# Hand-scheduled five-engine Bass kernel for a gated block: selective-scan cross-attention branch plus top-8-of-32 MoE FFN, pipelined across the four samples

A Trainium2 kernel in raw Bass, reviewed for correctness before it was run.

## The reference

~~~python
import numpy as np
import jax
import jax.numpy as jnp
def _softmax(x, axis=-1):
    return jax.nn.softmax(x, axis=axis)
def _gelu(x):
    return jax.nn.gelu(x, approximate=True)
def _silu(x):
    return jax.nn.silu(x)
def _sigmoid(x):
    return jax.nn.sigmoid(x)
def _layernorm(x, axis=-1, eps=1e-05):
    m = jnp.mean(x, axis=axis, keepdims=True)
    v = jnp.var(x, axis=axis, keepdims=True)
    return (x - m) / jnp.sqrt(v + eps)
def _scatter_add(tgt, idx, src, axis=0):
    return tgt.at[idx].add(src)
def _segment_sum(src, seg, n):
    return jax.ops.segment_sum(src, seg, n)
kernel_name = 'mk_flamingo_gated_d1_seqx_r8_43eec0'
def setup_inputs(seed: int=0):
    np.random.seed(seed)
    _w = jnp.asarray
    def _rec_inputs():
        import jax
        import jax.numpy as jnp
        _rk = jax.random.key(seed)
        x = 2.818e-05 + 1 * jax.random.normal(jax.random.fold_in(_rk, 1), (4, 256, 256), jnp.float32)
        _lenS = 256 - jax.random.randint(jax.random.fold_in(_rk, 7), (4,), 0, max(1, 256 // 4) + 1, jnp.int32)
        _lenS2 = 256 - jax.random.randint(jax.random.fold_in(_rk, 8), (4,), 0, max(1, 256 // 4) + 1, jnp.int32)
        _ctx_1024P = jax.random.normal(jax.random.fold_in(_rk, 11), (4, 16, 128), jnp.float32)
        _ctx_1024c = jax.random.dirichlet(jax.random.fold_in(_rk, 511), 0.3 * jnp.ones((16,), jnp.float32), (4, 256))
        _ctx_1024t = jnp.einsum('bsk,bkd->bsd', _ctx_1024c, _ctx_1024P)
        _ctx_1024t = _ctx_1024t * jax.lax.rsqrt(jnp.mean(jnp.square(_ctx_1024t)) + 1e-12) * 0.953939
        ctx_1024 = 7.22013e-05 + 1.00017 * (_ctx_1024t + 0.3 * jax.random.normal(jax.random.fold_in(_rk, 611), (4, 256, 128), jnp.float32))
        _g = jax.random.normal(jax.random.fold_in(_rk, 9001), (2, 1), jnp.float32)
        _g = jnp.sign(_g) * jnp.maximum(jnp.abs(_g), 1.0) + (_g == 0) * 1.0
        g_xattn = _g[0]
        g_ffn = _g[1]
        return (x, ctx_1024, g_xattn, g_ffn)
    x, ctx_1024, g_xattn, g_ffn = _rec_inputs()
    def _L0_xattn_setup():
        import jax, jax.numpy as jnp
        import numpy as np
        B_, L_, D_MODEL = (4, 256, 128)
        D_STATE, D_CONV, EXPAND = (16, 4, 2)
        D_INNER = EXPAND * D_MODEL
        DT_RANK = (D_MODEL + 15) // 16
        def silu(x):
            return x * jax.nn.sigmoid(x)
        key = jax.random.key(seed)
        ks = jax.random.split(key, 10)
        f32 = jnp.float32
        hidden_states = jax.random.normal(ks[0], (B_, L_, D_MODEL), dtype=f32)
        z = jax.random.normal(ks[1], (B_, D_INNER, L_), dtype=f32)
        in_proj_w = jax.random.normal(ks[2], (D_INNER, D_MODEL), dtype=f32) * 0.02
        conv_w = jax.random.normal(ks[3], (D_INNER, 1, D_CONV), dtype=f32) * 0.1
        conv_b = jax.random.normal(ks[4], (D_INNER,), dtype=f32) * 0.02
        x_proj_w = jax.random.normal(ks[5], (DT_RANK + 2 * D_STATE, D_INNER), dtype=f32) * 0.02
        dt_proj_w = jax.random.uniform(ks[6], (D_INNER, DT_RANK), dtype=f32, minval=-DT_RANK ** (-0.5), maxval=DT_RANK ** (-0.5))
        dt = jnp.exp(jax.random.uniform(ks[7], (D_INNER,), dtype=f32, minval=np.log(0.001), maxval=np.log(0.1)))
        dt_proj_b = jnp.log(jnp.expm1(dt))
        A_log = jnp.log(jnp.broadcast_to(jnp.arange(1, D_STATE + 1, dtype=f32), (D_INNER, D_STATE)))
        D = jnp.ones((D_INNER,), f32)
        return {'hidden_states': hidden_states, 'z': z, 'in_proj_w': in_proj_w, 'conv_w': conv_w, 'conv_b': conv_b, 'x_proj_w': x_proj_w, 'dt_proj_w': dt_proj_w, 'dt_proj_b': dt_proj_b, 'A_log': A_log, 'D': D}
    _L0_xattn_all = _L0_xattn_setup()
    _L0_xattn_in = {k: v for k, v in _L0_xattn_all.items() if k in ('in_proj_w', 'conv_w', 'conv_b', 'x_proj_w', 'dt_proj_w', 'dt_proj_b', 'A_log', 'D')}
    del _L0_xattn_all
    def _L0_ffn_setup():
        import jax, jax.numpy as jnp
        import numpy as np
        TOP_K = 8
        def _masked_routing(router_logits):
            T, E = router_logits.shape
            sel_w, sel_e = jax.lax.top_k(router_logits, TOP_K)
            sel_w = jax.nn.softmax(sel_w.astype(jnp.float32), axis=1)
            rows = jnp.arange(T)[:, None]
            masked = jnp.zeros((T, E), dtype=jnp.float32).at[rows, sel_e].set(sel_w)
            count = jnp.zeros((E,), dtype=jnp.int32).at[sel_e.reshape(-1)].add(1)
            return (masked, count)
        key = jax.random.key(seed)
        k1, k2, k3, k4, k5 = jax.random.split(key, 5)
        B, S, H, E, I = (1, 256, 256, 32, 96)
        return {'hidden_states': jax.random.normal(k1, (B, S, H), dtype=jnp.float32), 'gate_w': jax.random.normal(k2, (E, H), dtype=jnp.float32) * H ** (-0.5), 'w_gate_proj': jax.random.normal(k3, (E, I, H), dtype=jnp.float32) * H ** (-0.5), 'w_up_proj': jax.random.normal(k4, (E, I, H), dtype=jnp.float32) * H ** (-0.5), 'w_down_proj': jax.random.normal(k5, (E, H, I), dtype=jnp.float32) * I ** (-0.5)}
    _L0_ffn_all = _L0_ffn_setup()
    _L0_ffn_in = {k: v for k, v in _L0_ffn_all.items() if k in ('gate_w', 'w_gate_proj', 'w_up_proj', 'w_down_proj')}
    del _L0_ffn_all
    return {'x': x, 'ctx_1024': ctx_1024, 'g_xattn': g_xattn, 'g_ffn': g_ffn, 'L0_xattn_in_proj_w': _L0_xattn_in['in_proj_w'], 'L0_xattn_conv_w': _L0_xattn_in['conv_w'], 'L0_xattn_conv_b': _L0_xattn_in['conv_b'], 'L0_xattn_x_proj_w': _L0_xattn_in['x_proj_w'], 'L0_xattn_dt_proj_w': _L0_xattn_in['dt_proj_w'], 'L0_xattn_dt_proj_b': _L0_xattn_in['dt_proj_b'], 'L0_xattn_A_log': _L0_xattn_in['A_log'], 'L0_xattn_D': _L0_xattn_in['D'], 'L0_ffn_gate_w': _L0_ffn_in['gate_w'], 'L0_ffn_w_gate_proj': _L0_ffn_in['w_gate_proj'], 'L0_ffn_w_up_proj': _L0_ffn_in['w_up_proj'], 'L0_ffn_w_down_proj': _L0_ffn_in['w_down_proj']}
def reference(x, ctx_1024, g_xattn, g_ffn, L0_xattn_in_proj_w, L0_xattn_conv_w, L0_xattn_conv_b, L0_xattn_x_proj_w, L0_xattn_dt_proj_w, L0_xattn_dt_proj_b, L0_xattn_A_log, L0_xattn_D, L0_ffn_gate_w, L0_ffn_w_gate_proj, L0_ffn_w_up_proj, L0_ffn_w_down_proj):
    import jax
    import jax.numpy as jnp
    def _L0_xattn_ref(hidden_states, z, in_proj_w, conv_w, conv_b, x_proj_w, dt_proj_w, dt_proj_b, A_log, D):
        import jax, jax.numpy as jnp
        import numpy as np
        B_, L_, D_MODEL = (4, 256, 128)
        D_STATE, D_CONV, EXPAND = (16, 4, 2)
        D_INNER = EXPAND * D_MODEL
        DT_RANK = (D_MODEL + 15) // 16
        def silu(x):
            return x * jax.nn.sigmoid(x)
        Bsz, L, _ = hidden_states.shape
        d_inner, _, d_conv = conv_w.shape
        dt_rank = dt_proj_w.shape[1]
        d_state = A_log.shape[1]
        x = jnp.einsum('bld,ed->bel', hidden_states, in_proj_w)
        xc = jax.lax.conv_general_dilated(x, conv_w, window_strides=(1,), padding=[(d_conv - 1, 0)], feature_group_count=d_inner, dimension_numbers=('NCH', 'OIH', 'NCH'))
        x = silu(xc + conv_b[None, :, None])
        x_dbl = jnp.einsum('bdl,ed->bel', x, x_proj_w)
        dt_low, Bm, Cm = jnp.split(x_dbl, [dt_rank, dt_rank + d_state], axis=1)
        dt = jnp.einsum('brl,dr->bdl', dt_low, dt_proj_w)
        dt = jax.nn.softplus(dt + dt_proj_b[None, :, None])
        A = -jnp.exp(A_log)
        dt_t = jnp.moveaxis(dt, -1, 0)
        B_t = jnp.moveaxis(Bm, -1, 0)
        C_t = jnp.moveaxis(Cm, -1, 0)
        u_t = jnp.moveaxis(x, -1, 0)
        def step(state, inp):
            d, b, c, u = inp
            dA = jnp.exp(d[..., None] * A)
            state = state * dA + (d * u)[..., None] * b[:, None, :]
            y = jnp.einsum('bdn,bn->bd', state, c)
            return (state, y)
        state0 = jnp.zeros((Bsz, d_inner, d_state), x.dtype)
        _, ys = jax.lax.scan(step, state0, (dt_t, B_t, C_t, u_t))
        y = jnp.moveaxis(ys, 0, 2)
        y = y + D[None, :, None] * x
        y = y * silu(z)
        return jnp.swapaxes(y, 1, 2)
    def _L0_ffn_ref(hidden_states, gate_w, w_gate_proj, w_up_proj, w_down_proj):
        import jax, jax.numpy as jnp
        import numpy as np
        TOP_K = 8
        def _masked_routing(router_logits):
            T, E = router_logits.shape
            sel_w, sel_e = jax.lax.top_k(router_logits, TOP_K)
            sel_w = jax.nn.softmax(sel_w.astype(jnp.float32), axis=1)
            rows = jnp.arange(T)[:, None]
            masked = jnp.zeros((T, E), dtype=jnp.float32).at[rows, sel_e].set(sel_w)
            count = jnp.zeros((E,), dtype=jnp.int32).at[sel_e.reshape(-1)].add(1)
            return (masked, count)
        B, S, H = hidden_states.shape
        x = hidden_states.reshape(-1, H)
        router_logits = x @ gate_w.T
        masked_w, _count = _masked_routing(router_logits)
        g = jnp.einsum('th,eih->tei', x, w_gate_proj)
        u = jnp.einsum('th,eih->tei', x, w_up_proj)
        h = jax.nn.silu(g) * u
        h = h * masked_w[:, :, None]
        out = jnp.einsum('tei,ehi->th', h, w_down_proj)
        return out.reshape(B, S, H)
    x = x + jnp.tanh(g_xattn[0]) * _L0_xattn_ref(ctx_1024, _layernorm(x, axis=-1), L0_xattn_in_proj_w, L0_xattn_conv_w, L0_xattn_conv_b, L0_xattn_x_proj_w, L0_xattn_dt_proj_w, L0_xattn_dt_proj_b, L0_xattn_A_log, L0_xattn_D)
    x = x + jnp.tanh(g_ffn[0]) * _L0_ffn_ref(_layernorm(x, axis=-1), L0_ffn_gate_w, L0_ffn_w_gate_proj, L0_ffn_w_up_proj, L0_ffn_w_down_proj)
    return x
_drawn_inputs = setup_inputs
def setup_inputs(seed=0):
    import zlib
    import numpy as np
    out = dict(_drawn_inputs(seed))
    spreads = {'L0_xattn_D': (1.0, 0.6)}
    factors = {'ctx_1024': 4.004,
     'L0_xattn_in_proj_w': 3.955,
     'L0_xattn_conv_w': 3.94,
     'L0_xattn_conv_b': 6.547,
     'L0_xattn_x_proj_w': 8.0,
     'L0_xattn_dt_proj_w': 8.0,
     'L0_xattn_dt_proj_b': 8.0,
     'L0_xattn_A_log': 8.0,
     'L0_ffn_gate_w': 8.0,
     'L0_ffn_w_gate_proj': 8.0,
     'L0_ffn_w_up_proj': 8.0,
     'L0_ffn_w_down_proj': 8.0}
    for name, (base, spread) in spreads.items():
        noise = np.random.default_rng([zlib.crc32(name.encode()), seed]).standard_normal(out[name].shape)
        drawn = base * np.exp(spread * noise) if base else spread * noise
        out[name] = jnp.asarray(drawn.astype(out[name].dtype))
    for name, factor in factors.items():
        out[name] = (out[name] * factor).astype(out[name].dtype)
    return out
~~~

## The kernel

A first version; none has passed the check yet.

The kernel computes the whole block in raw Bass, with every semaphore placed by hand. It projects, convolves and gates all four samples once, scans state pairs with DVE `tensor_tensor_scan`, and sums the states into PSUM through identity matmuls. While sample b scans, the PE, ACT and DVE also run the expert FFN of sample b-1. Gate and up weights are split into fp16 high and low parts. The B/C rows and routing weights are split into three bf16 parts, so that fast matmuls keep near-fp32 accuracy.

~~~python
from contextlib import ExitStack
import concourse.bass as bass
from concourse import mybir
F32 = mybir.dt.float32
F16 = mybir.dt.float16
BF16 = mybir.dt.bfloat16
ALU = mybir.AluOpType
ACT = mybir.ActivationFunctionType
P = 128
B = 4
L = 256
DM = 128
H = 2
NS = 16
TAPS = 4
RANK = 8
E = 32
TOP = 8
UNITS = 96
M = E * UNITS // P
HL = H * L
PARTS = 3 * 32
STEPS = NS // 2
BODIES = 4
SPB = STEPS // BODIES
PAIRS = M // 2
PPB = PAIRS // BODIES
CHUNKS = 8
CT = M // CHUNKS
EPS = 1e-5
XSCALE = 256.0
WSCALE = 64.0
CREDIT = 2
SPLITS = 5
UNSCALE = 1.0 / (XSCALE * WSCALE)
ACT_A, ACT_XP, ACT_TC, ACT_TZ, ACT_DTL, ACT_HI, ACT_ABS, ACT_EXP, ACT_LN = 2, 6, 7, 8, 9, 10, 14, 15, 16
DVE_VAR1, DVE_XC, DVE_ZH, DVE_U, DVE_BC, DVE_W1, DVE_SETUP = 24, 32, 41, 42, 47, 48, 52
PE_LOW, PE_BC, PE_DT = 5, 6, 7
COLS = {}
_at = 0
for _name, _n in (("conv_w", H * TAPS), ("conv_b", H), ("dt_b", H), ("D", H), ("A_log", H * NS),
                  ("xw_bc", H * PARTS), ("xw_dt", H * RANK), ("gate", H * E), ("g", 2),
                  ("in_w", H * P), ("ident", P)):
    COLS[_name] = (_at, _at + _n)
    _at += _n
NPACK = _at
def build(nc, ctx_t, x, packed, dt_w, sel, esel, w_gu, w_dn, out):
    with ExitStack() as stack:
        def sb(name, shape, dt=F32):
            return stack.enter_context(nc.sbuf_tensor(name, shape, dt))
        def sem(name):
            return stack.enter_context(nc.semaphore(name))
        pk = sb("pk", [P, NPACK])
        ctxT = sb("ctxT", [P, B * L])
        xs = sb("xs", [P, B, 2, L])
        dtw = sb("dtw", [RANK, H * P])
        selT = sb("selT", [PARTS, 32], BF16)
        eselT = sb("eselT", [PARTS, M * P], BF16)
        stage = sb("stage", [P, 2, CT * 4 * P])
        whi = sb("whi", [P, M, 4, P], F16)
        wlo = sb("wlo", [P, M, 4, P], F16)
        wd = sb("wd", [P, M, L])
        xp = sb("xp", [P, B, H, TAPS - 1 + L])
        xc = sb("xc", [P, B, H, L])
        x2 = sb("x2", [P, 2, L])
        sz = sb("sz", [P, B, H, L])
        u = sb("u", [P, B, H, L])
        dt = sb("dt", [P, B, H, L])
        du = xc
        bc = sb("bc", [PARTS, B, L], BF16)
        dA = sb("dA", [P, 2, 2, H, L])
        tmp = dA[:, :, :, :, :].rearrange("p i k h l -> p (i k) h l")
        bcr = ctxT[0:PARTS, :].rearrange("p (b l) -> p b l", b=B)
        dtl = tmp[0:RANK, :, 0, :]
        Aneg = sb("Aneg", [P, H * NS])
        cwh = sb("cwh", [P, H * TAPS])
        cbh = sb("cbh", [P, H])
        diagD = sb("diagD", [P, H, P])
        tg = sb("tg", [P, 2])
        st1 = sb("st1", [P, B * H, 6])
        mv1 = sb("mv1", [P, B * H, 2])
        half_pow = sb("half_pow", [P, B * H])
        rs1 = sb("rs1", [P, B * H])
        X = sb("X", [P, 2, 2, H, L])
        Pr = sb("Pr", [P, 2, 2, H, L])
        Sm = sb("Sm", [P, 2, HL])
        yz = sb("yz", [P, H, L])
        st2 = sb("st2", [P, 2, 6])
        mv2 = sb("mv2", [P, 2, 2])
        rs2 = sb("rs2", [P, 2])
        xn = sb("xn", [P, 2, L])
        xnT = sb("xnT", [P, 2, L])
        xhi = sb("xhi", [P, 2, L], F16)
        xlo = sb("xlo", [P, 2, L], F16)
        lg = sb("lg", [P, 2, E])
        mx8 = sb("mx8", [P, 2, 8])
        nmx = sb("nmx", [P, 2])
        rep = sb("rep", [P, 2, E])
        ex = sb("ex", [P, 2, E])
        em = sb("em", [P, 2, E])
        den = sb("den", [P, 2])
        rden = sb("rden", [P, 2])
        w3 = sb("w3", [P, 2, 3, E])
        ws = sb("ws", [PARTS, L], BF16)
        wsr = sb("wsr", [PARTS, L])
        zeros = sb("zeros", [P, 2 * L], BF16)
        Tt = sb("Tt", [P, 2 * L])
        At = sb("At", [P, 2 * L])
        xp_flat = xp[:, :, :, :].rearrange("p b h l -> p (b h l)")
        Ct = xp_flat[:, 0:2 * L]
        Ht = xp_flat[:, 2 * L:(1 + PPB) * 2 * L].rearrange("p (q i t) -> p q i t", q=PPB, i=2)
        ob = sb("ob", [P, 2, L])
        def col(name, a=0, n=None):
            lo, hi = COLS[name]
            return pk[:, lo + a:(hi if n is None else lo + a + n)]
        ident = col("ident")
        ps = stack.enter_context(nc.psum_tensor("ps", [P, 8, 2 * L], F32))
        pj = ps[:, 0:4, :].rearrange("p b (h l) -> p b h l", h=H)
        pbc = ps[0:PARTS, 4:6, :].rearrange("p a (b l) -> p (a b) l", b=2)
        plow = ps[0:RANK, 6:8, :].rearrange("p a (b l) -> p (a b) l", b=2)
        Y = ps[:, 0, :]
        Yh = Y.rearrange("p (h l) -> p h l", h=H)
        LG = ps[:, 0, 0:2 * E].rearrange("p (t e) -> p t e", t=2)
        Bp = ps[:, 1, :].rearrange("p (k l) -> p k l", k=2)
        Cp = ps[:, 2, :].rearrange("p (k l) -> p k l", k=2)
        G, U, W = (ps[:, n, :] for n in (3, 4, 5))
        O = ps[:, 6, :]
        Oh = O.rearrange("p (i f) -> p i f", i=2)
        TW = ps[0:PARTS, 7, 0:L]
        T = ps[:, 7, :].rearrange("p (i f) -> p i f", i=2)
        packed_in = sem("packed_in")
        ctx_in = sem("ctx_in")
        x_in = sem("x_in")
        dtw_in = sem("dtw_in")
        sel_in = sem("sel_in")
        esel_in = sem("esel_in")
        wd_in = sem("wd_in")
        gu_in = [sem("gu_in0"), sem("gu_in1")]
        gu_hi = sem("gu_hi")
        gu_scaled = sem("gu_scaled")
        gu_lo = sem("gu_lo")
        dve_set = sem("dve_set")
        act_set = sem("act_set")
        pool_set = sem("pool_set")
        pe_set = sem("pe_set")
        dA_ready = sem("dA_ready")
        dA_free = sem("dA_free")
        b_ready = sem("b_ready")
        c_ready = sem("c_ready")
        dbu_done = sem("dbu_done")
        state_done = sem("state_done")
        prod_done = sem("prod_done")
        pair_done = sem("pair_done")
        y_done = sem("y_done")
        yz_ready = sem("yz_ready")
        yT_ready = sem("yT_ready")
        x2_ready = sem("x2_ready")
        stats_ready = sem("stats_ready")
        mean_ready = sem("mean_ready")
        var_ready = sem("var_ready")
        rstd_ready = sem("rstd_ready")
        xn_ready = sem("xn_ready")
        xnT_ready = sem("xnT_ready")
        xnT_kept = sem("xnT_kept")
        xhi_ready = sem("xhi_ready")
        xlo_ready = sem("xlo_ready")
        lg_ready = sem("lg_ready")
        lg_kept = sem("lg_kept")
        mx8_ready = sem("mx8_ready")
        nmx_ready = sem("nmx_ready")
        rep_ready = sem("rep_ready")
        mask_ready = sem("mask_ready")
        ex_ready = sem("ex_ready")
        den_ready = sem("den_ready")
        rden_ready = sem("rden_ready")
        w3_ready = sem("w3_ready")
        wT_ready = sem("wT_ready")
        split_step = sem("split_step")
        g_ready = sem("g_ready")
        u_ready = sem("u_ready")
        w_ready = sem("w_ready")
        tanh_done = sem("tanh_done")
        silu_done = sem("silu_done")
        glu_done = sem("glu_done")
        h_done = sem("h_done")
        down_done = sem("down_done")
        out_ready = sem("out_ready")
        out_sent = sem("out_sent")
        block = stack.enter_context(nc.Block())
        def batch(t, b):
            return t[:, bass.ds(b, 1), :, :].rearrange("p o h l -> p (o h) l")
        @block.sync
        def _(sp):
            sp.dma_start(ctxT[:, :], ctx_t).then_inc(ctx_in, 16)
            sp.dma_start(pk[:, :], packed).then_inc(packed_in, 16)
            sp.dma_start(selT[:, :], sel).then_inc(sel_in, 16)
            sp.dma_start(dtw[:, :], dt_w).then_inc(dtw_in, 16)
            sp.dma_start(xs[:, :, :, :], x.rearrange("b (h p) l -> p b h l", p=P)).then_inc(x_in, 16)
            for c in range(CHUNKS):
                if c >= 2:
                    sp.wait_ge(gu_lo, c - 1)
                sp.dma_start(stage[:, c % 2, :], w_gu[c]).then_inc(gu_in[c % 2], 16)
            sp.dma_start(wd[:, :, :], w_dn).then_inc(wd_in, 16)
            sp.dma_start(eselT[:, :], esel).then_inc(esel_in, 16)
            for b in range(B):
                sp.wait_ge(out_ready, b + 1)
                sp.dma_start(out[b].rearrange("(i p) f -> p i f", p=P), ob[:, :, :]).then_inc(out_sent, 16)
            sp.wait_ge(out_sent, 16 * B)
        @block.gpsimd
        def _(pool):
            nc.gpsimd.memset(half_pow[:, :], -0.5).then_inc(pool_set, 1)
            pool.wait_ge(pool_set, 1)
            pool.wait_ge(dve_set, DVE_VAR1)
            nc.gpsimd.tensor_tensor(rs1[:, :], mv1[:, :, 1], half_pow[:, :], ALU.pow).then_inc(pool_set, 1)
            def split_low(c):
                pool.wait_ge(gu_scaled, c + 1)
                nc.gpsimd.tensor_tensor(
                    wlo[:, CT * c:CT * c + CT, :, :].rearrange("p m w c -> p (m w c)"), stage[:, c % 2, :],
                    whi[:, CT * c:CT * c + CT, :, :].rearrange("p m w c -> p (m w c)"),
                    ALU.subtract).then_inc(gu_lo, 1)
            def pair(s, i):
                pool.wait_ge(prod_done, s + 1 + CREDIT)
                pool.wait_ge(y_done, s + 1)
                nc.gpsimd.tensor_tensor(Sm[:, i, :].rearrange("p (h l) -> p h l", h=H), Pr[:, i, 0, :, :],
                                        Pr[:, i, 1, :, :], ALU.add).then_inc(pair_done, 1)
            def rstd(b):
                pool.wait_ge(var_ready, b + 1)
                nc.gpsimd.tensor_tensor(rs2[:, :], mv2[:, :, 1], half_pow[:, 0:2], ALU.pow)\
                    .then_inc(rstd_ready, 1)
            for c in range(3):
                split_low(c)
            for s in range(STEPS):
                if s + 3 < CHUNKS:
                    split_low(s + 3)
                pair(s, s % 2)
            rstd(0)
            with pool.Fori(1, B) as b:
                with pool.Fori(0, BODIES) as j:
                    for i in range(SPB):
                        pair(b * STEPS + j * SPB + i, i % 2)
                rstd(b)
        @block.scalar
        def _(act):
            n = [0]
            def link(ins):
                n[0] += 1
                ins.then_inc(act_set, 1)
                return n[0]
            act.wait_ge(packed_in, 16)
            link(nc.scalar.activation(tg[:, :], col("g"), ACT.Tanh))
            assert link(nc.scalar.activation(Aneg[:, :], col("A_log"), ACT.Exp)) == ACT_A
            for b in range(B):
                act.wait_ge(pe_set, b + 1)
                link(nc.scalar.activation(xp[:, b, :, TAPS - 1:], pj[:, b, :, :], ACT.Copy))
            assert n[0] == ACT_XP
            act.wait_ge(dve_set, DVE_XC)
            assert link(nc.scalar.activation(tmp[:, :, :, :], xc[:, :, :, :], ACT.Tanh)) == ACT_TC
            act.wait_ge(dve_set, DVE_ZH)
            assert link(nc.scalar.activation(Pr[:, :, :, :, :], X[:, :, :, :, :], ACT.Tanh)) == ACT_TZ
            act.wait_ge(pe_set, PE_LOW)
            assert link(nc.scalar.activation(dtl[:, :, :], plow, ACT.Copy)) == ACT_DTL
            act.wait_ge(pe_set, PE_BC)
            assert link(nc.scalar.activation(bc[:, :, :], pbc, ACT.Copy)) == ACT_HI
            act.wait_ge(pe_set, PE_DT)
            for h in range(H):
                link(nc.scalar.activation(xc[:, :, h, :], pj[:, :, h, :], ACT.Abs, bias=col("dt_b", h, 1)))
                link(nc.scalar.activation(dt[:, :, h, :], pj[:, :, h, :], ACT.Relu, bias=col("dt_b", h, 1)))
            assert n[0] == ACT_ABS
            act.wait_ge(act_set, ACT_ABS)
            assert link(nc.scalar.activation(xp[:, :, :, 0:L], xc[:, :, :, :], ACT.Exp, scale=-1.0)) == ACT_EXP
            act.wait_ge(dve_set, DVE_W1)
            assert link(nc.scalar.activation(tmp[:, :, :, :], xc[:, :, :, :], ACT.Ln)) == ACT_LN
            def split_high(c):
                act.wait_ge(gu_in[c % 2], 16 * (c // 2 + 1))
                nc.scalar.activation(whi[:, CT * c:CT * c + CT, :, :].rearrange("p m w c -> p (m w c)"),
                                     stage[:, c % 2, :], ACT.Copy, scale=WSCALE).then_inc(gu_hi, 1)
                act.wait_ge(gu_hi, c + 1)
                nc.scalar.activation(stage[:, c % 2, :], stage[:, c % 2, :], ACT.Copy,
                                     scale=WSCALE).then_inc(gu_scaled, 1)
            def decay(s, b, n0, i):
                act.wait_ge(dA_free, s + 1)
                for k in range(2):
                    for h in range(H):
                        ins = nc.scalar.activation(
                            dA[:, i, k, h, 1:], batch(dt, b)[:, h, 1:], ACT.Exp,
                            scale=Aneg[:, bass.ds(n0 + (h * NS + k), 1)])
                ins.then_inc(dA_ready, 1)
            def tanh(t):
                act.wait_ge(g_ready, t + 1)
                nc.scalar.activation(Tt[:, :], G, ACT.Tanh, scale=0.5 * UNSCALE).then_inc(tanh_done, 1)
            def hand_over(b):
                act.wait_ge(xnT_ready, b + 1)
                nc.scalar.activation(xnT[:, :, :], T, ACT.Copy).then_inc(xnT_kept, 1)
                nc.scalar.activation(xhi[:, :, :], T, ACT.Copy, scale=XSCALE).then_inc(xhi_ready, 1)
                act.wait_ge(nmx_ready, b + 1)
                for i in range(2):
                    ins = nc.scalar.activation(ex[:, i, :], lg[:, i, :], ACT.Exp, bias=nmx[:, i:i + 1])
                ins.then_inc(ex_ready, 1)
            for c in range(3):
                split_high(c)
            act.wait_ge(dve_set, DVE_SETUP)
            for s in range(STEPS):
                decay(s, 0, 2 * s, s % 2)
                if s + 3 < CHUNKS:
                    split_high(s + 3)
            hand_over(0)
            with act.Fori(1, B) as b:
                with act.Fori(0, BODIES) as j:
                    for q in range(PPB):
                        tanh((b - 1) * PAIRS + j * PPB + q)
                        if q < SPB:
                            decay(b * STEPS + j * SPB + q, b, j * (2 * SPB) + 2 * q, q)
                hand_over(b)
            with act.Fori(0, BODIES) as j:
                for q in range(PPB):
                    tanh((B - 1) * PAIRS + j * PPB + q)
        @block.vector
        def _(dve):
            n = [0]
            def step(ins):
                n[0] += 1
                ins.then_inc(dve_set, 1)
                return n[0]
            def link(ins):
                step(ins)
                dve.wait_ge(dve_set, n[0])
                return n[0]
            dve.sem_inc(down_done, PPB)
            for credited in (prod_done, pair_done, y_done):
                dve.sem_inc(credited, CREDIT)
            step(nc.vector.memset(zeros[:, :], 0.0))
            step(nc.vector.memset(xp[:, :, :, 0:TAPS - 1], 0.0))
            dve.wait_ge(packed_in, 16)
            step(nc.vector.tensor_scalar(cwh[:, :], col("conv_w"), 0.5, None, ALU.mult))
            step(nc.vector.tensor_scalar(cbh[:, :], col("conv_b"), 0.5, None, ALU.mult))
            for h in range(H):
                step(nc.vector.tensor_scalar(diagD[:, h, :], ident, col("D", h, 1), None, ALU.mult))
            dve.wait_ge(act_set, ACT_A)
            link(nc.vector.tensor_scalar(Aneg[:, :], Aneg[:, :], -1.0, None, ALU.mult))
            dve.wait_ge(x_in, 16)
            for r in range(B * H):
                step(nc.vector.bn_stats(st1[:, r, :], xs[:, r // H, r % H, :]))
            dve.wait_ge(dve_set, n[0])
            for r in range(B * H):
                step(nc.vector.bn_aggr(mv1[:, r, :], st1[:, r, :]))
            dve.wait_ge(dve_set, n[0])
            assert link(nc.vector.tensor_scalar(mv1[:, :, 1], mv1[:, :, 1], EPS, None, ALU.add)) == DVE_VAR1
            for h in range(H):
                if h == 0:
                    dve.wait_ge(act_set, ACT_XP)
                step(nc.vector.tensor_scalar(xc[:, :, h, :], xp[:, :, h, 0:L], cwh[:, h * TAPS:h * TAPS + 1],
                                             cbh[:, h:h + 1], ALU.mult, ALU.add))
            for k in range(1, TAPS):
                for h in range(H):
                    dve.wait_ge(dve_set, n[0] - 1)
                    step(nc.vector.scalar_tensor_tensor(xc[:, :, h, :], xp[:, :, h, k:k + L],
                                                        cwh[:, h * TAPS + k:h * TAPS + k + 1],
                                                        xc[:, :, h, :], ALU.mult, ALU.add))
            assert n[0] == DVE_XC
            dve.wait_ge(pool_set, 2)
            link(nc.vector.tensor_scalar(rs1[:, :], rs1[:, :], 0.5, None, ALU.mult))
            Xr = X[:, :, :, :, :].rearrange("p i k h l -> p (i k h) l")
            for r in range(B * H):
                step(nc.vector.tensor_scalar(Xr[:, r, :], xs[:, r // H, r % H, :], mv1[:, r, 0:1],
                                             rs1[:, r:r + 1], ALU.subtract, ALU.mult))
            assert n[0] == DVE_ZH
            dve.wait_ge(act_set, ACT_TC)
            dve.wait_ge(dve_set, DVE_XC)
            assert link(nc.vector.scalar_tensor_tensor(u[:, :, :, :], tmp[:, :, :, :], 1.0, xc[:, :, :, :],
                                                       ALU.add, ALU.mult)) == DVE_U
            dve.wait_ge(act_set, ACT_TZ)
            dve.wait_ge(dve_set, DVE_ZH)
            step(nc.vector.scalar_tensor_tensor(
                sz[:, :, :, :].rearrange("p b h l -> p (b h l)"),
                Pr[:, :, :, :, :].rearrange("p i k h l -> p (i k h l)"), 1.0,
                X[:, :, :, :, :].rearrange("p i k h l -> p (i k h l)"), ALU.add, ALU.mult))
            dve.wait_ge(act_set, ACT_HI)
            link(nc.vector.tensor_tensor(bcr[:, :, :], pbc, bc[:, :, :], ALU.subtract))
            link(nc.vector.tensor_copy(bc[0:64, :, :], bcr[0:64, :, :]))
            link(nc.vector.tensor_tensor(bcr[0:32, :, :], bcr[0:32, :, :], bc[0:32, :, :], ALU.subtract))
            assert link(nc.vector.tensor_copy(bc[0:32, :, :], bcr[0:32, :, :])) == DVE_BC
            dve.wait_ge(act_set, ACT_EXP)
            assert link(nc.vector.tensor_scalar(xc[:, :, :, :], xp[:, :, :, 0:L], 1.0, None, ALU.add)) == DVE_W1
            xe = xp[:, :, :, 0:L].rearrange("p b h l -> p (b h) l")
            xw = xc[:, :, :, :].rearrange("p b h l -> p (b h) l")
            link(nc.vector.scalar_tensor_tensor(xe, xw, -1.0, xe, ALU.add, ALU.subtract))
            link(nc.vector.tensor_tensor(dt[:, :, :, :].rearrange("p b h l -> p (b h) l"),
                                         dt[:, :, :, :].rearrange("p b h l -> p (b h) l"), xe, ALU.subtract))
            dve.wait_ge(act_set, ACT_LN)
            link(nc.vector.tensor_tensor(dt[:, :, :, :], dt[:, :, :, :], tmp[:, :, :, :], ALU.add))
            assert link(nc.vector.tensor_tensor(du[:, :, :, :], dt[:, :, :, :], u[:, :, :, :],
                                                ALU.mult)) == DVE_SETUP
            for i in range(2):
                nc.vector.memset(dA[:, i, :, :, 0:1], 0.0).then_inc(dA_free, 1)
            def drive(s, b, i):
                dve.wait_ge(b_ready, s + 1)
                dve.wait_ge(prod_done, s + 1)
                nc.vector.tensor_tensor(
                    X[:, i, :, :, :], batch(du, b).unsqueeze(1).to_broadcast([P, 2, H, L]),
                    Bp.unsqueeze(2).to_broadcast([P, 2, H, L]), ALU.mult).then_inc(dbu_done, 1)
            def scan(s, i):
                dve.wait_ge(dA_ready, s + 1)
                dve.wait_ge(dbu_done, s + 1)
                nc.vector.tensor_tensor_scan(
                    X[:, i, :, :, :].rearrange("p k h l -> p (k h l)"),
                    dA[:, i, :, :, :].rearrange("p k h l -> p (k h l)"),
                    X[:, i, :, :, :].rearrange("p k h l -> p (k h l)"), 0.0, ALU.mult, ALU.add)\
                    .then_inc(dA_free, 1)
            def product(s, i):
                dve.wait_ge(c_ready, s + 1)
                dve.wait_ge(dA_free, s + 3)
                dve.wait_ge(pair_done, s + 1)
                nc.vector.tensor_tensor(
                    Pr[:, i, :, :, :], X[:, i, :, :, :],
                    Cp.unsqueeze(2).to_broadcast([P, 2, H, L]), ALU.mult).then_inc(prod_done, 1)
            def silu(t):
                dve.wait_ge(tanh_done, t + 1)
                dve.wait_ge(glu_done, t)
                nc.vector.scalar_tensor_tensor(At[:, :], Tt[:, :], 1.0, G, ALU.add,
                                               ALU.mult).then_inc(silu_done, 1)
            def glu(t):
                dve.wait_ge(u_ready, t + 1)
                dve.wait_ge(h_done, t)
                dve.wait_ge(silu_done, t + 1)
                nc.vector.scalar_tensor_tensor(Ct, U, 0.5 * UNSCALE * UNSCALE, At[:, :], ALU.mult,
                                               ALU.mult).then_inc(glu_done, 1)
            def weigh(t, q):
                dve.wait_ge(w_ready, t + 1)
                dve.wait_ge(down_done, t + 1)
                dve.wait_ge(glu_done, t + 1)
                nc.vector.tensor_tensor(Ht[:, q, :, :].rearrange("p i t -> p (i t)"), Ct, W,
                                        ALU.mult).then_inc(h_done, 1)
            def hand_over(b):
                dve.wait_ge(y_done, (b + 1) * STEPS + CREDIT)
                nc.vector.tensor_tensor(yz[:, :, :], Yh, batch(sz, b), ALU.mult).then_inc(yz_ready, 1)
                dve.wait_ge(yT_ready, b + 1)
                nc.vector.scalar_tensor_tensor(x2[:, :, :], T, tg[:, 0:1], batch(xs, b), ALU.mult,
                                               ALU.add).then_inc(x2_ready, 1)
                dve.wait_ge(x2_ready, b + 1)
                for i in range(2):
                    ins = nc.vector.bn_stats(st2[:, i, :], x2[:, i, :])
                ins.then_inc(stats_ready, 1)
                dve.wait_ge(stats_ready, 1)
                dve.wait_ge(stats_ready, b + 1)
                for i in range(2):
                    ins = nc.vector.bn_aggr(mv2[:, i, :], st2[:, i, :])
                ins.then_inc(mean_ready, 1)
                dve.wait_ge(mean_ready, b + 1)
                nc.vector.tensor_scalar(mv2[:, :, 1], mv2[:, :, 1], EPS, None, ALU.add).then_inc(var_ready, 1)
                dve.wait_ge(rstd_ready, b + 1)
                for i in range(2):
                    ins = nc.vector.tensor_scalar(xn[:, i, :], x2[:, i, :], mv2[:, i, 0:1],
                                                  rs2[:, i:i + 1], ALU.subtract, ALU.mult)
                ins.then_inc(xn_ready, 1)
                dve.wait_ge(xhi_ready, b + 1)
                nc.vector.scalar_tensor_tensor(xlo[:, :, :], T, XSCALE, xhi[:, :, :], ALU.mult,
                                               ALU.subtract).then_inc(xlo_ready, 1)
                dve.wait_ge(lg_ready, b + 1)
                nc.vector.tensor_copy(lg[:, :, :], LG).then_inc(lg_kept, 1)
                dve.wait_ge(lg_kept, 1)
                dve.wait_ge(lg_kept, b + 1)
                for i in range(2):
                    ins = nc.vector.max(mx8[:, i, :], lg[:, i, :])
                ins.then_inc(mx8_ready, 1)
                dve.wait_ge(mx8_ready, b + 1)
                nc.vector.tensor_scalar(nmx[:, :], mx8[:, :, 0], -1.0, None, ALU.mult).then_inc(nmx_ready, 1)
                for i in range(2):
                    ins = nc.vector.match_replace(rep[:, i, :], mx8[:, i, :], lg[:, i, :], -3.0e38)
                ins.then_inc(rep_ready, 1)
                dve.wait_ge(rep_ready, b + 1)
                nc.vector.tensor_tensor(rep[:, :, :], rep[:, :, :], lg[:, :, :], ALU.not_equal)\
                    .then_inc(mask_ready, 1)
                dve.wait_ge(mask_ready, b + 1)
                dve.wait_ge(ex_ready, b + 1)
                for i in range(2):
                    ins = nc.vector.tensor_tensor_reduce(em[:, i, :], ex[:, i, :], rep[:, i, :], 1.0, 0.0,
                                                         ALU.mult, ALU.add, den[:, i:i + 1])
                ins.then_inc(den_ready, 1)
                dve.wait_ge(den_ready, b + 1)
                nc.vector.reciprocal(rden[:, :], den[:, :]).then_inc(rden_ready, 1)
                dve.wait_ge(rden_ready, b + 1)
                for i in range(2):
                    ins = nc.vector.tensor_scalar(w3[:, i, :, :], em[:, i:i + 1, :].to_broadcast([P, 3, E]),
                                                  rden[:, i:i + 1], None, ALU.mult)
                ins.then_inc(w3_ready, 1)
                dve.wait_ge(wT_ready, b + 1)
                nc.vector.tensor_copy(ws[:, :], TW).then_inc(split_step, 1)
                dve.wait_ge(split_step, SPLITS * b + 1)
                nc.vector.tensor_tensor(wsr[:, :], TW, ws[:, :], ALU.subtract).then_inc(split_step, 1)
                dve.wait_ge(split_step, SPLITS * b + 2)
                nc.vector.tensor_copy(ws[0:64, :], wsr[0:64, :]).then_inc(split_step, 1)
                dve.wait_ge(split_step, SPLITS * b + 3)
                nc.vector.tensor_tensor(wsr[0:32, :], wsr[0:32, :], ws[0:32, :], ALU.subtract)\
                    .then_inc(split_step, 1)
                dve.wait_ge(split_step, SPLITS * b + 4)
                nc.vector.tensor_copy(ws[0:32, :], wsr[0:32, :]).then_inc(split_step, 1)
            def output(b):
                dve.wait_ge(down_done, (b + 1) * PAIRS + PPB)
                dve.wait_ge(out_sent, 16 * b)
                nc.vector.scalar_tensor_tensor(ob[:, :, :], Oh, tg[:, 1:2], x2[:, :, :], ALU.mult,
                                               ALU.add).then_inc(out_ready, 1)
            for s in range(STEPS):
                drive(s, 0, s % 2)
                scan(s, s % 2)
                product(s, s % 2)
            hand_over(0)
            with dve.Fori(1, B) as b:
                with dve.Fori(0, BODIES) as j:
                    for q in range(PPB):
                        t = (b - 1) * PAIRS + j * PPB + q
                        s = b * STEPS + j * SPB
                        silu(t)
                        if q == 0:
                            drive(s, b, 0)
                        elif q == 1:
                            product(s, 0)
                        else:
                            scan(s + 1, 1)
                        glu(t)
                        if q == 0:
                            scan(s, 0)
                        elif q == 1:
                            drive(s + 1, b, 1)
                        else:
                            product(s + 1, 1)
                        weigh(t, q)
                output(b - 1)
                hand_over(b)
            with dve.Fori(0, BODIES) as j:
                for q in range(PPB):
                    t = (B - 1) * PAIRS + j * PPB + q
                    silu(t)
                    glu(t)
                    weigh(t, q)
            output(B - 1)
        @block.tensor
        def _(pe):
            mm = nc.tensor.matmul
            pe.wait_ge(packed_in, 16)
            pe.wait_ge(ctx_in, 16)
            for b in range(B):
                for h in range(H):
                    ins = mm(pj[:, b, h, :], col("in_w", h * P, P), ctxT[:, b * L:(b + 1) * L],
                             start=True, stop=True)
                ins.then_inc(pe_set, 1)
            pe.wait_ge(dve_set, DVE_U)
            for out_rows, name, rows in ((plow, "xw_dt", RANK), (pbc, "xw_bc", PARTS)):
                for a in range(2):
                    for h in range(H):
                        ins = mm(out_rows[:, 2 * a:2 * a + 2, :], col(name, h * rows, rows),
                                 u[:, 2 * a:2 * a + 2, h, :], start=(h == 0), stop=(h == 1))
                ins.then_inc(pe_set, 1)
            pe.wait_ge(dtw_in, 16)
            pe.wait_ge(act_set, ACT_DTL)
            for h in range(H):
                for b in range(B):
                    ins = mm(pj[:, b, h, :], dtw[:, h * P:(h + 1) * P], dtl[:, b, :], start=True, stop=True)
            ins.then_inc(pe_set, 1)
            def rows_to_all(bank, s, b, row, ready):
                for k in range(2):
                    ins = mm(bank[:, k, :], selT[:, bass.ds(row + k, 1)].to_broadcast([PARTS, P]),
                             bc[:, bass.ds(b, 1), :].rearrange("p o l -> p (o l)"), start=True, stop=True)
                ins.then_inc(ready, 1)
            def b_rows(s, b, n0):
                pe.wait_ge(dbu_done, s)
                rows_to_all(Bp, s, b, n0, b_ready)
            def c_rows(s, b, n0):
                pe.wait_ge(prod_done, s + CREDIT)
                rows_to_all(Cp, s, b, n0 + NS, c_ready)
            def skip(b):
                for h in range(H):
                    ins = mm(Yh[:, h, :], diagD[:, h, :], batch(u, b)[:, h, :], start=(h == 0), stop=True,
                             skip_group_check=True)
                return ins
            def accumulate(s, i):
                pe.wait_ge(pair_done, s + 1 + CREDIT)
                mm(Y, ident, Sm[:, i, :], start=False, stop=True, skip_group_check=True).then_inc(y_done, 1)
            def gate_up(t, m):
                for bank, w, done, lag, ready in ((G, 0, silu_done, 0, g_ready), (U, 1, glu_done, 0, u_ready)):
                    pe.wait_ge(done, t)
                    for i in range(2):
                        n = 0
                        for k in range(2):
                            for a, x_part in ((whi, xhi), (whi, xlo), (wlo, xhi)):
                                ins = mm(bank[:, i * L:(i + 1) * L],
                                         a[:, bass.ds(m + i, 1), 2 * w + k, :].rearrange("p o c -> p (o c)"),
                                         x_part[:, k, :], start=(n == 0), stop=(n == 5))
                                n += 1
                    ins.then_inc(ready, 1)
                pe.wait_ge(h_done, t)
                for i in range(2):
                    ins = mm(W[:, i * L:(i + 1) * L], eselT[:, bass.ds((m + i) * P, P)], ws[:, :],
                             start=True, stop=True)
                ins.then_inc(w_ready, 1)
            def down(t, m, q):
                pe.wait_ge(h_done, t + 1)
                for i in range(2):
                    for a in range(2):
                        ins = mm(Oh[:, a, :], Ht[:, q, i, a * P:(a + 1) * P],
                                 wd[:, bass.ds(m + i, 1), :].rearrange("p o f -> p (o f)"), start=False,
                                 stop=True, skip_group_check=True)
                ins.then_inc(down_done, 1)
            def clear_out(b):
                pe.wait_ge(out_ready, b)
                mm(O, zeros[:, 0:P], zeros[:, :], start=True, stop=True, skip_group_check=True)
            def hand_over(b):
                pe.wait_ge(yz_ready, b + 1)
                pe.wait_ge(split_step, SPLITS * b)
                for i in range(2):
                    for h in range(H):
                        ins = nc.tensor.transpose(T[:, i, h * P:(h + 1) * P], yz[:, h, i * P:(i + 1) * P], ident)
                ins.then_inc(yT_ready, 1)
                pe.wait_ge(xn_ready, b + 1)
                for i in range(2):
                    for k in range(2):
                        ins = nc.tensor.transpose(T[:, k, i * P:(i + 1) * P], xn[:, i, k * P:(k + 1) * P], ident)
                ins.then_inc(xnT_ready, 1)
                pe.wait_ge(xnT_kept, b + 1)
                for i in range(2):
                    for k in range(2):
                        ins = mm(LG[:, i, :], xnT[:, k, i * P:(i + 1) * P], col("gate", k * E, E),
                                 start=(k == 0), stop=(k == 1))
                ins.then_inc(lg_ready, 1)
                pe.wait_ge(w3_ready, b + 1)
                pe.wait_ge(xlo_ready, b + 1)
                for i in range(2):
                    ins = nc.tensor.transpose(TW[:, i * P:(i + 1) * P],
                                              w3[:, i, :, :].rearrange("p q e -> p (q e)"), ident)
                ins.then_inc(wT_ready, 1)
            pe.wait_ge(sel_in, 16)
            pe.wait_ge(dve_set, DVE_SETUP)
            skip(0)
            for s in range(STEPS):
                b_rows(s, 0, 2 * s)
                if s:
                    accumulate(s - 1, (s - 1) % 2)
                c_rows(s, 0, 2 * s)
            accumulate(STEPS - 1, (STEPS - 1) % 2)
            hand_over(0)
            pe.wait_ge(gu_lo, CHUNKS)
            pe.wait_ge(wd_in, 16)
            pe.wait_ge(esel_in, 16)
            def scan_body(b, j, last):
                s = b * STEPS + j * SPB
                n0 = j * (2 * SPB)
                for q in range(PPB):
                    t = (b - 1) * PAIRS + j * PPB + q
                    m = j * (2 * PPB) + 2 * q
                    if q == 0:
                        b_rows(s, b, n0)
                    if q == 1:
                        b_rows(s + 1, b, n0 + 2)
                    if not (last and q == PPB - 1):
                        gate_up(t + 1, m + 2)
                    if q == 0:
                        c_rows(s, b, n0)
                    if q == 1:
                        c_rows(s + 1, b, n0 + 2)
                    down(t, m, q)
                    if q == 2:
                        accumulate(s, 0)
                accumulate(s + 1, 1)
            def tail_body(j, last):
                for q in range(PPB):
                    t = (B - 1) * PAIRS + j * PPB + q
                    m = j * (2 * PPB) + 2 * q
                    if not (last and q == PPB - 1):
                        gate_up(t + 1, m + 2)
                    down(t, m, q)
            def start_tiles(b):
                pe.wait_ge(split_step, SPLITS * (b + 1))
                clear_out(b)
                gate_up(b * PAIRS, 0)
            with pe.Fori(1, B) as b:
                start_tiles(b - 1)
                skip(b)
                with pe.Fori(0, BODIES - 1) as j:
                    scan_body(b, j, False)
                scan_body(b, BODIES - 1, True)
                hand_over(b)
            start_tiles(B - 1)
            with pe.Fori(0, BODIES - 1) as j:
                tail_body(j, False)
            tail_body(BODIES - 1, True)
def kernel(**inputs):
    import numpy as np
    import ml_dtypes
    import concourse.bacc as bacc
    from concourse import mybir as mb
    from concourse.bass_utils import run_bass_kernel_spmd
    a = {k: np.asarray(v) for k, v in inputs.items()}
    f = np.float32
    def halves(v):
        return v.reshape(H, P, -1).transpose(1, 0, 2).reshape(P, -1)
    xw = a["L0_xattn_x_proj_w"]
    bc_rows = np.tile(xw[RANK:].T, (1, 3))
    packed = np.concatenate([
        halves(a["L0_xattn_conv_w"].reshape(H * P, TAPS)), halves(a["L0_xattn_conv_b"][:, None]),
        halves(a["L0_xattn_dt_proj_b"][:, None]), halves(a["L0_xattn_D"][:, None]),
        halves(a["L0_xattn_A_log"]), halves(bc_rows), halves(xw[:RANK].T), halves(a["L0_ffn_gate_w"].T),
        np.tile(np.concatenate([a["g_xattn"], a["g_ffn"]])[None, :], (P, 1)),
        a["L0_xattn_in_proj_w"].T, np.eye(P, dtype=f)], axis=1)
    sel = (np.arange(PARTS)[:, None] % 32 == np.arange(32)[None, :]).astype(ml_dtypes.bfloat16)
    esel = (np.arange(PARTS)[:, None] % 32 == np.arange(M * P)[None, :] // UNITS).astype(ml_dtypes.bfloat16)
    gu = np.stack([a["L0_ffn_w_gate_proj"], a["L0_ffn_w_up_proj"]]).reshape(2, CHUNKS, CT, P, 2, P)
    gu = gu.transpose(1, 5, 2, 0, 4, 3).reshape(CHUNKS, P, CT * 4 * P)
    dn = a["L0_ffn_w_down_proj"].transpose(0, 2, 1).reshape(M, P, L).transpose(1, 0, 2)
    arrays = {
        "ctx_t": a["ctx_1024"].reshape(B * L, DM).T, "x": a["x"], "packed": packed,
        "dt_w": a["L0_xattn_dt_proj_w"].T, "sel": sel, "esel": esel, "w_gu": gu, "w_dn": dn,
    }
    arrays = {k: np.ascontiguousarray(v) for k, v in arrays.items()}
    nc = bacc.Bacc("TRN2", target_bir_lowering=False, num_devices=1)
    args = [nc.dram_tensor(k, v.shape, mb.dt.from_np(v.dtype), kind="ExternalInput").ap()
            for k, v in arrays.items()]
    args.append(nc.dram_tensor("out", (B, L, L), mb.dt.float32, kind="ExternalOutput").ap())
    build(nc, *args)
    r = run_bass_kernel_spmd(nc, [arrays], core_ids=[0])
    return r.results[0]["out"]
~~~

## The check

The check is the build for the chip, then a run in the instruction-level simulator with its race detector on. The run must end, and the outputs must be finite and agree with the reference within bounds. The ways it can end:

A. it passes
B. a data race: two accesses to the same memory (SBUF, PSUM or DRAM) that nothing orders, a PSUM bank conflict among them
C. a semaphore race: a wait that different increments can meet, or an increment or clear that is not ordered with a wait and can change what the wait sees
D. deadlock or hang: instructions wait on each other for ever, whether the build finds the cycle, the simulator stops, or the run times out
E. NaN or inf turns up in an output or on the way
F. wrong values: finite, but they differ from the reference by more than the check allows
G. a read of memory that was never written or still holds another tile's data, or an access out of bounds
H. the build refuses the kernel: no space, an operand or instruction that the hardware rules do not allow, or a check of the builder such as low-precision accumulation
I. the chip stops the program with an error

## The review, before the run

**Space.** The SBUF tensors add up to about 202.5 KB per partition. The Trainium skill's page "SBUF — State Buffer" gives about 208 KiB usable on trn2, so they fit. PSUM is one 8-bank tensor.

**Setup counters.**
- The DVE steps recount to 24, 32, 41, 42, 47, 48, 52, and the ACT steps to 2, 6, 7, 8, 9, 10, 14, 15, 16. Both match the constants.
- `dtl` overwrites part of `tmp` only after `PE_LOW`, which follows `DVE_U`, the last read of the tanh.
- `du = xc` is written after `ACT_LN`.
- `bcr` reuses `ctxT` long after the input projection.
- `Ct` and `Ht` end at element 2048 of the 2072 in `xp`, whose last setup read is DVE step 50.

**Scan ring, with CREDIT = 2.**
- `drive(s)` waits `prod_done >= s+1`, so product(s-2) has released `X[i]`.
- `product(s)` waits `pair_done >= s+1`, so pair(s-2) has released `Pr[i]`.
- `pair(s)` waits `y_done >= s+1`, so accumulate(s-2) has released `Sm[i]`.
- `decay(s)` waits `dA_free >= s+1`. Two memsets plus s-1 scans means scan(s-2) is done.
- Single-buffered `Bp` and `Cp` are guarded by `dbu_done >= s` and `prod_done >= s+2`.
- Each credit is issued first on DVE. Every PE or Pool increment of those semaphores depends on later DVE work, so no wait is ambiguous.

**FFN ring.**
- `gate_up(t)` waits silu(t-1), glu(t-1) and weigh(t-1) for banks 3, 4 and 5.
- `weigh(t)` needs `down_done >= t+1`. With three credits that is down(t-3), matching `Ht[q]`.
- `Tt` is safe because G(t) already waited for silu(t-1).

**Deadlock.** One merged body traces through.
- PE issues b_rows(s), gate_up(t+1), c_rows(s), down(t). DVE reaches product(s) only at q=1, after c_rows(s).
- weigh(t+1) sits behind drive(s+1), whose rows PE issues before the gate_up that waits on that weigh.
- In the first sample, pair(s) sits behind split_low(s+3), then split_high(s+3), decay(s) and scan(s-2). No cycle forms.
- The chunk c DMA waits split_low(c-2).

**Hand-over.**
- Bank 7 is ordered by `yT_ready`, `xn_ready`, `xnT_ready`, `xhi_ready`, `xlo_ready`, `wT_ready` and `split_step >= 5*b`.
- Bank 0 passes from Y to LG after `yz_ready`, and back to `skip(b)` after `split_step >= 5*b`.
- `clear_out` waits for the previous output read.
- `ob` is rewritten only after `out_sent >= 16*b`.
- `wait_ge(stats_ready, 1)` and its `lg_kept` twin are redundant but harmless.

**PSUM bits.** `skip` starts on h=0 only, so h=1 overwrites onto cleared bits. This is the first idiom in the Trainium skill's "PSUM — Partial Sum Buffer" page. `clear_out` writes the whole bank before `start=False` matmuls. Other groups sharing a bank run one after another.

**Layouts.** These match the reference: `gu` transposed to (chunk, p, m, gate/up, k, unit), `esel` by `// UNITS`, conv tap k reading `xp[l+k]`, and the transposed residual.

**Numerics.**
- Column 0 of `dA` is zero, so the flattened scan restarts per row.
- Softplus uses relu plus log1p with a rounding correction, so tiny dt survives the n^8 decay factors.
- fp16 operands peak far below 65504. `0.5 * UNSCALE * UNSCALE` cancels both scales.
- A routing flip would move only a small eighth weight.

**Uninitialised reads.** Pad columns, `dA` column 0, `zeros` and `half_pow` are all written first.

**Least trust.** The builder's operand rules deserve the least. The tanh over `Pr[:, :, :, :, :]` has four free dimensions and the `u` `scalar_tensor_tensor` has three. Both are contiguous, so they should merge. `scale=Aneg[:, bass.ds(...)]` puts a register offset in a scale pointer, and `selT[...].to_broadcast` is a step-0 stationary operand. GpSimd `pow` and positional `tensor_tensor_reduce` also rest on the builder.

A 0.64, B 0.07, C 0.04, D 0.04, E 0.02, F 0.06, G 0.02, H 0.10, I 0.01

Forecast: A

## The result

The version passed the check.

## Why

The version passed. No earlier attempt and no run with a part removed is shown, so the reasons come from the code. Every slip below is not run.

**Scan ring.** The credits come from `dve.sem_inc(credited, CREDIT)`, before any other DVE work.
- `drive(s)` waits `prod_done >= s + 1`. With two credits that means s-1 products, so product(s-2) has finished with `X[i]`.
- `product(s)` on `pair_done` and `pair(s)` on `y_done` have the same count for `Pr[i]` and `Sm[i]`.
- `decay(s)` waits `dA_free >= s + 1`. Two memsets and s-1 scans mean scan(s-2) is done with `dA[i]`.

With a credit of 3 and the `s + 1` waits unchanged, those waits alone would no longer show that the reader of a `Pr` or `Sm` slot had finished.

**One merged body.** PE issues `b_rows(s)`, `gate_up(t+1)`, `c_rows(s)`, `down(t)`.
- The third part of `gate_up(t+1)` waits `h_done >= t + 1`, which is weigh(t). On DVE, weigh(t) follows drive(s) and scan(s). Those need `b_ready`, already issued, and the decay that ACT issues before tanh(t+1).
- `product(s, 0)` stands at q=1, after `weigh(t)`. Placed before weigh(t), it would wait for `c_rows(s)`, behind a `gate_up` that waits for weigh(t): a cycle.
- `b_rows(s + 1, ...)` stands before the q=1 `gate_up` for the same reason.

**Shared PSUM banks.** ACT and DVE both read G, in turn: `silu` waits `tanh_done >= t + 1`, and the next G write waits `silu_done`. In bank 7, ACT reads T twice and DVE reads it for `xlo` only after `xhi_ready`. PE writes TW there only after `xlo_ready`. Without the `xlo_ready` wait, only the longer route to `w3_ready` would order PE behind the DVE read.

**Accumulation bits.** `skip` uses `start=(h == 0)`. Its first matmul clears the bank's bits; the second lands on clear bits and overwrites. Every `accumulate` then adds. With `start=True` on both, h=0's bits would be cleared again, and the first accumulate would replace its D term with no error. `clear_out` sets all 512 columns of bank 6 before the `start=False` down matmuls, after `out_ready >= b`.

**Weight stream.** Two chunks can be in flight, each parity with its own `gu_in[c % 2]`. Chunk c waits `gu_lo >= c - 1`, so split_low(c-2) has read its slot. With a single semaphore for both, one chunk's increments could meet the other's wait.

**Buffers kept across samples.** `xhi`, `xlo`, `ws` and `x2` are single. PE issues all of sample b-1's `gate_up` calls before `hand_over(b)`, whose transposes raise `xnT_ready` and `wT_ready`. ACT and DVE wait for these before rewriting the first three, DVE through `xhi_ready` in the case of `xlo`. `x2` is rewritten after `output(b - 1)` and behind the wait for `yT_ready`, which covers that read: PE's transposes waited for `yz_ready`, which DVE raises after `output(b - 1)`.

**Numerics.** Column 0 of `dA` is zero, so each 256-step row of the flattened scan starts afresh. `xe` becomes the rounding error of 1+e, and subtracting it keeps log1p for small e. That matters because the decay rates are n^8, up to about 4.3e9. Scaled fp16 operands stay in the low thousands at most, and `0.5 * UNSCALE * UNSCALE` removes both scales.

**Not settled.** The pass gives no error margin. It does not show how close any routing choice lay to a flip, nor whether the three-part bf16 split was needed.

## On a chip

No chip run is shown. The Trainium skill's page "ScalarE: Activation LUTs" measures `exp` up to 165 ULP off on trn2 for inputs in [1,2), and this kernel leans on table-based `Exp`, `Ln` and `Tanh` ahead of n^8 decay rates, so the margin on silicon is open. Speed and real overlap of the engines are open as well, since no timing is shown.

## The review in hindsight

The forecast was right. What decided it was turning credits into numbers: "Two memsets plus s-1 scans means scan(s-2) is done", the same for the other ring semaphores, and then a walk through one merged body that placed `product(s)` after `c_rows(s)`.

There are three real gaps. The operand rules were named as least trusted and left at "should merge"; the build accepted those operands, but the review did not close the point from the code. The claim that a routing flip "would move only a small eighth weight" has no number behind it, and the run does not measure it. The buffers kept single across samples, `xhi`, `xlo`, `ws`, `xnT` and `x2`, were not traced, nor was the ACT and DVE sharing of bank 3 through `tanh_done`. All of these are ordered in the code, so the omission did no harm here.

## What to carry to other kernels

In a hand-synchronised ring, rewrite each wait as "which trip of which reader is finished", with credits and initial memsets counted in, and compare it with the slot index. When two pipelines are merged on in-order engines, walk one body on every engine and check that each producer is issued ahead of any wait that depends on its consumer. Where several column groups are open for accumulation at once in one PSUM bank and quadrant, check that their columns are disjoint and that no matmul after the first issued there clears the bits, since on a chip a second clear turns the other group's next add into an overwrite with no error. Groups that finish one after another, like the two halves in `gate_up`, may each clear.
